# Batched cross-attention followed by a routed mixture-of-experts feed-forward layer

A Trainium2 kernel in raw Bass, and a series of changes to it. Each change is traced through the code, then its result is given.

The kernel walks the batch in groups of `GB` = 4 and runs one program per engine queue, ordered only by counting semaphores. In the first pass `x` is normalised and projected, queries and keys are packed by DMA into `packed`, and each of the 8 units of a group goes through scores, maxima, transposed scores, exponent and values. The attention output plus residual collects in `xb`, double-buffered by `n % 2`, and is stored to the DRAM scratch `x2_dram`. The second pass loads those rows back with `ffn_load`, normalises them, routes each token to an expert and runs the expert layers, reusing `xb`, `packed` and `pT`. Most buffers are reused only after a wait on the semaphore that counts their last reader.

## The inputs

The reference program's inputs, by name, type and shape:

~~~text
x: float32 [128, 128, 256]
ctx_1024: float32 [128, 128, 256]
L0_xattn_wq_w: float32 [256, 256]
L0_xattn_wq_b: float32 [256]
L0_xattn_wk_w: float32 [256, 256]
L0_xattn_wk_b: float32 [256]
L0_xattn_wv_w: float32 [256, 256]
L0_xattn_wv_b: float32 [256]
L0_xattn_wo_w: float32 [256, 256]
L0_xattn_wo_b: float32 [256]
L0_ffn_Wg: float32 [8, 256]
L0_ffn_ln_scale: float32 [8, 256]
L0_ffn_ln_bias: float32 [8, 256]
L0_ffn_W1: float32 [8, 256, 64]
L0_ffn_b1: float32 [8, 64]
L0_ffn_W2: float32 [8, 64, 256]
L0_ffn_b2: float32 [8, 256]
~~~

## The kernel

This version passes the check below. Parts that the changes do not touch are left out, as marked.

~~~python
from contextlib import ExitStack
import concourse.bass as bass
from concourse import mybir
F32 = mybir.dt.float32
F32R = mybir.dt.float32r
BF16 = mybir.dt.bfloat16
ALU = mybir.AluOpType
ACT = mybir.ActivationFunctionType
AX_X = mybir.AxisListType.X
P = 128
EPS = 1e-5
FAR = -float(2**30)
def at(per_group, group, k):
    return group * per_group + k
def wait(engine, semaphore, value):
    if value > 0:
        engine.wait_ge(semaphore, value)
def xattn_moe(nc, x, ctx_in, wq, bq, wk, bk, wv, bv, wo, bo, wg, ln_s, ln_b, w1, b1, w2, b2, out):
    BATCH, T, D = x.shape
    E, _, HID = w1.shape
    DH = 16
    H = D // DH
    C = D // P
    HC = H // C
    GB = 4
    GT = GB * T
    GROUPS = BATCH // GB
    UNITS = GB * C
    MC = E * HID // P
    LAST = GROUPS - 1
    EC = P // HID
    assert T == P and D == 256 and GROUPS % 2 == 0 and GROUPS > 4 and GROUPS * GB == BATCH
    Q_PARTS = (0, 0, 0, 1, 1, 2)
    K_PARTS = (0, 1, 2, 0, 1, 0)
    NPROD = len(Q_PARTS)
    KP = NPROD * DH
    PACK = 16 * NPROD
    EP = 32
    HP = 2 * DH
    ITEMS = 10
    x_v = x.rearrange("(g b) t d -> g t b d", b=GB)
    c_v = ctx_in.rearrange("(g b) t d -> g t b d", b=GB)
    out_v = out.rearrange("(g b) t d -> g t b d", b=GB)
    x2_dram = nc.dram_tensor("x2_scratch", [BATCH, T, D], F32, kind="Internal").ap()
    x2_v = x2_dram.rearrange("(g b) t d -> g t b d", b=GB)
    with ExitStack() as stack:
        def sb(name, shape, dt=F32):
            return stack.enter_context(nc.sbuf_tensor(name, shape, dt))
        def sem(name):
            return stack.enter_context(nc.semaphore(name))
        ident = sb("ident", [P, P])
        ident_bf = sb("ident_bf", [P, P], BF16)
        ones_row = sb("ones_row", [1, P])
        far_sel = sb("far_sel", [E, MC * EC, HID], BF16)
        wqT, wkT, wvT, woT = ([sb(n + part, [P, C, D]) for part in ("_hi", "_lo")] for n in ("wqT", "wkT", "wvT", "woT"))
# ... lines 56 to 80 left out
        shift = sb("shift", [P, GB])
        eps = sb("eps", [P, GB])
        xn = sb("xn", [P, GB, D])
        xT = [sb("xT" + part, [P, C, GT]) for part in ("_hi", "_lo")]
        cT = [sb("cT" + part, [P, C, GT]) for part in ("_hi", "_lo")]
        z32 = [sb("q32", [P, C, GT]), sb("k32", [P, C, GT])]
        parts = [sb("q_parts", [P, 3, C, GT], BF16), sb("k_parts", [P, 3, C, GT], BF16)]
        packed = [[sb(f"{z}_packed{n}", [P, H, GT], BF16) for n in range(2)] for z in "qk"]
        v1 = [sb(f"v{n}", [P, GB, H, HP]) for n in range(2)]
        xb = [sb(f"xb{n}", [P, GB, D]) for n in range(2)]
        negmax = [sb(f"negmax{n}", [P, HC]) for n in range(2)]
        negmax_p = [sb(f"negmax_p{n}", [P, 2 * HC], BF16) for n in range(2)]
        negmaxT = [sb(f"negmaxT{n}", [2 * HC, P], BF16) for n in range(2)]
        pT = [sb(f"pT{n}", [P, HC * P]) for n in range(2)]
        w1s = pT[1][:].rearrange("p (c e h) -> p c e h", c=C, e=E)
        w2s = pT[0][:].rearrange("p (m d) -> p m d", m=MC)
        recip = sb("recip", [P, H])
        uvT = sb("uvT", [P, 512])
        attn = sb("attn", [P, H, DH])
        aT = [[sb(f"aT{n}{part}", [P, C, P]) for part in ("_hi", "_lo")] for n in range(2)]
        SPLIT = ((0, 0), (0, 1), (1, 0))
        def rows_of(packed_n):
            return packed_n[:, :, :].rearrange("p h t -> p (h t)").bitcast(F32).rearrange("p (m t) -> p m t", t=GT)
        hT_hi, hT_lo = ([rows_of(packed[0][n])[:, k * MC:(k + 1) * MC, :] for n in range(2)] for k in range(2))
        xhT_hi, xhT_lo = ([rows_of(packed[1][n])[:, k * C:(k + 1) * C, :] for n in range(2)] for k in range(2))
        xhT = z32
        hidden32 = [pT[m // 2][:, m % 2 * GT:(m % 2 + 1) * GT] for m in range(MC)]
        logitT = sb("logitT", [P, P])
        top = sb("top", [P, GB])
        hit = sb("hit", [P, GB, E])
        first = sb("first", [P, GB, E])
        onehot = sb("onehot", [P, GB, 3, EP], BF16)
        onehotT = [sb(f"onehotT{n}", [3 * EP, GT], BF16) for n in range(2)]
        offhotT = [sb(f"offhotT{n}", [3 * EP, GT], BF16) for n in range(2)]
        def psum(name, shape, dt=F32):
            return stack.enter_context(nc.psum_tensor(name, shape, dt))
# ... lines 117 to 124 left out
        def slot(m, j):
            return j * C + m
        Y_BANK = (0, 1, 0, 0)
        def y_ps(b):
            return pp_ps[Y_BANK[b]][:, 0:D]
        def later(n, u, units):
            n, u = n + (u + units) // UNITS, (u + units) % UNITS
            return (n, u) if n <= LAST else None
        s_small, s_w, s_wf = sem("small_loaded"), sem("weights_loaded"), sem("ffn_weights_loaded")
        s_const, s_wt, s_wtc = sem("constants"), sem("weight_transposed"), sem("weight_kept")
        s_b2z, s_wl, s_pad, s_bo = (sem(n) for n in ("b2_cleared", "weight_lo_done", "pad_rows_cleared", "bo_kept"))
        s_set, s_pc = sem("dve_setup"), sem("pool_constant_step")
        s_rowh = sem("bias_rows_by_head")
        ld_x, ld_c = [sem(f"x_loaded{n}") for n in range(2)], sem("ctx_loaded")
        st_x2 = [sem(f"x2_stored{n}") for n in range(2)]
        pk = [[sem(f"{z}_packed_done{n}") for n in range(2)] for z in "qk"]
        s_bn, s_mv, s_ve, s_nm, s_rstd, s_shift, s_xn, s_xb = (sem(n) for n in (
            "bn_stats_done", "mean_var_done", "var_eps_done", "neg_mean_done", "rstd_done", "shift_done", "xn_done",
            "xb_done"))
        ld_mx = [sem(f"max_rows_loaded{n}") for n in range(2)]
        s_tl = sem("transposed_lo_done")
        s_pp, s_pe = sem("projection_in_psum"), sem("projection_kept")
        s_r, s_mid, s_lo = sem("remainder_done"), sem("mid_done"), sem("lo_done")
        s_s, s_red, s_hi, s_mp, s_mt, s_mte, s_st, s_exp, s_pv, s_rc, s_nrm = (sem(n) for n in (
            "scores_ready", "max_done", "max_hi_done", "max_parts_done", "max_transposed", "max_kept",
            "scoresT_ready", "exp_done", "pv_ready", "recip_done", "attn_normed"))
        s_uv, s_tpv = sem("pvT_kept"), sem("pv_transposed")
        s_at, s_ath, s_ate = sem("attn_transposed"), sem("attnT_hi_done"), sem("attnT_kept")
        s_y, s_x2 = sem("wo_ready"), sem("x2_done")
        CONSTS = 4 + E + 1 + 2 + 1 + 1
        SETUP_DVE = C + 7 + 4
        SLICES = [((1, 5),), ((1, 6),), ((1, 7),), ((1, 8),), ((1, 9),), ((2, 0), (2, 1)), ((2, 2), (2, 3)), ((2, 4),)]
        def turned_at(n, u):
            n, b = (n, u // 2 - 1 - (u + 1) % 2) if u > 2 else (n - 1, GB - 2 + (u + 1) // 2)
            return (n, b) if n >= 0 else None
        NR = 3 * C + MC
        def by_head(t):
            return t.rearrange("p c (m d h) -> p (c m) h d", m=C, h=HC)
        def in_bank(ps, by_heads):
            return ps[:].rearrange("p (k h d) -> p k h d", k=C * C, h=HC) if by_heads else ps[:]
        weight_banks = []
        for dst in (wqT, wkT):
            weight_banks.append((by_head(dst[0][:]).bitcast(F32R), C * D, True))
        for dst in (wvT, woT):
            weight_banks.append((dst[0][:].rearrange("p c d -> p (c d)").bitcast(F32R), C * D, False))
        BANKS = len(weight_banks) + 2
        f_ld = [sem(f"ffn_x2_loaded{n}") for n in range(2)]
# ... lines 172 to 177 left out
        f_hh, f_hl, f_xh, f_xl, f_cp = (sem("ffn_" + n) for n in (
            "hidden_hi_done", "hidden_lo_done", "xhatT_hi_done", "xhatT_lo_done", "x2_copied"))
        f_gl, f_gle = sem("ffn_logitsT_in_psum"), sem("ffn_logitsT_kept")
        GK = 5
        tr_ps = pp_ps
# ... lines 183 to 185 left out
        g_ps = t_ps[:, P:P + GB * EP].rearrange("p (b e) -> p b e", e=EP)[:, :, 0:E]
        onehotT_ps = pv_ps[0:3 * EP, 0:GT // 2].bitcast(BF16)
        def ffn_load(sp, n):
            src = x2_v[n]
            wait(sp, f_xn, at(GB, n - 2, GB))
            wait(sp, f_cp, at(1, n - 2, 1))
            sp.dma_start(xin[n % 2][:], src).then_inc(f_ld[n % 2], 16)
        def ffn_sync(sp):
            def store(n):
                dst = out_v[n]
                sp.wait_ge(f_out, at(GB, n, GB))
                sp.dma_start(dst, xb[n % 2][:]).then_inc(f_st[n % 2], 16)
            def group(n):
                if n + 2 <= LAST:
                    ffn_load(sp, n + 2)
                store(n)
            for n in range(GROUPS):
                group(n)
            for n in range(2):
                sp.wait_ge(f_st[n], 8 * GROUPS)
        def ffn_pool(pool):
            g = nc.gpsimd
            def norm(n):
                one = at(1, n, 1)
                pool.wait_ge(f_mv, at(GB, n, GB))
                g.tensor_tensor(ve[:], mv[:, :, 1], eps[:], ALU.add).then_inc(f_v1, 1)
                pool.wait_ge(f_v1, one)
                g.tensor_tensor(rstd[:], ve[:], neg_half[:], ALU.pow).then_inc(f_r1, 1)
                pool.wait_ge(f_r1, one)
                g.tensor_tensor(ve[:], mv[:, :, 1], rstd[:], ALU.mult).then_inc(f_v2, 1)
                pool.wait_ge(f_v2, one)
                g.tensor_tensor(rstd2[:], ve[:], rstd[:], ALU.mult).then_inc(f_v3, 1)
                pool.wait_ge(f_v3, one)
                g.tensor_tensor(ve[:], rstd2[:], eps[:], ALU.add).then_inc(f_v4, 1)
                pool.wait_ge(f_v4, one)
                g.tensor_tensor(rstd2[:], ve[:], neg_half[:], ALU.pow).then_inc(f_r2, 1)
                pool.wait_ge(f_r2, one)
                g.tensor_tensor(rstd[:], rstd[:], rstd2[:], ALU.mult).then_inc(f_r12, 1)
            def lo_of_xT(n):
                pool.wait_ge(f_xh, at(C, n, C))
                g.tensor_tensor(xhT_lo[n % 2][:, 1, :].bitcast(F32R), xhT[n % 2][:, 1, :], xhT_hi[n % 2][:, 1, :],
                                ALU.subtract).then_inc(f_xl, 1)
            norm(0)
            norm(1)
            lo_of_xT(0)
            def group(n):
                more = n < LAST
                if n + 2 <= LAST:
                    norm(n + 2)
                if more:
                    lo_of_xT(n + 1)
            for n in range(GROUPS):
                group(n)
        def ffn_act(act):
            a = nc.scalar
            def keep_xT(n, c):
                act.wait_ge(f_tr, at(C, n, c + 1))
                a.copy(xhT[n % 2][:, c, :], tr_ps[c][:]).then_inc(f_tre, 1)
            def keep_onehot(n):
                act.wait_ge(f_ot, at(1, n, 1))
                a.activation(offhotT[n % 2][:], onehotT_ps, ACT.Copy, bias=-1.0).then_inc(f_ote, 1)
            def gelu(n, m):
                act.wait_ge(f_h, at(MC, n, m + 1))
                wait(act, f_hl, at(MC, n - 1, m + 1))
                a.activation(hidden32[m], h_ps[m % 2], ACT.Gelu, bias=c1[:, m:m + 1]).then_inc(f_he, 1)
            def copy(n):
                act.wait_ge(f_ld[n % 2], (n // 2 + 1) * 16)
                wait(act, f_st[n % 2], (n // 2) * 16)
                a.copy(xb[n % 2][:], xin[n % 2][:]).then_inc(f_cp, 1)
            for c in range(C):
                keep_xT(0, c)
            act.wait_ge(st_x2[0], 8 * GROUPS)
            copy(0)
            def group(n):
                keep_onehot(n)
                for m in range(MC):
                    gelu(n, m)
                    if m == 1:
                        a.copy(onehotT[n % 2][:], onehotT_ps)
                    if m == 1 and n < LAST:
                        if n == 0:
                            act.wait_ge(st_x2[1], 8 * GROUPS)
                        copy(n + 1)
                if n < LAST:
                    for c in range(C):
                        keep_xT(n + 1, c)
            for n in range(GROUPS):
                group(n)
        def ffn_stats_of(dve, n):
            v = nc.vector
            dve.wait_ge(f_ld[n % 2], (n // 2 + 1) * 16)
# ... lines 277 to 309 left out
            def keep_logits(n):
                dve.wait_ge(f_gl, at(1, n, 1))
                v.tensor_copy(logitT[:], gT_ps).then_inc(f_gle, 1)
            def add(n, b):
                dve.wait_ge(f_y, at(GB, n, b + 1))
                if b == 0:
                    dve.wait_ge(f_cp, at(1, n, 1))
                xr = xb[n % 2][:, b, :]
                v.tensor_tensor(xr, xr, o_ps[b % 2], ALU.add).then_inc(f_out, 1)
            def split_hidden(n, m):
                dve.wait_ge(f_he, at(MC, n, m + 1))
                hi, lo = hT_hi[n % 2][:, m, :], hT_lo[n % 2][:, m, :]
                v.tensor_copy(hi.bitcast(F32R), hidden32[m]).then_inc(f_hh, 1)
                dve.wait_ge(f_hh, at(MC, n, m + 1))
                v.tensor_tensor(lo.bitcast(F32R), hidden32[m], hi, ALU.subtract).then_inc(f_hl, 1)
# ... lines 325 to 334 left out
            def group(n):
                more = n < LAST
                if more:
                    ffn_normalise(dve, n + 1)
                for m in range(MC):
                    split_hidden(n, m)
                if n + 2 <= LAST:
                    ffn_stats_of(dve, n + 2)
                add(n, 0)
                if more:
                    split_xT(n + 1)
                add(n, 1)
                if more:
                    keep_logits(n + 1)
                add(n, 2)
                if more:
                    route(n + 1)
                add(n, 3)
            for n in range(GROUPS):
                group(n)
        def ffn_pe(pe):
# ... lines 356 to 371 left out
            def turn_logits(n):
                pe.wait_ge(f_gle, at(1, n, 1))
                t.transpose(t_ps[:, P:2 * P], logitT[:], ident[:]).then_inc(f_g, 1)
            def turn_onehot(n):
                pe.wait_ge(f_gk, at(GK, n, GK))
                wait(pe, f_ote, at(1, n, 0))
                for b in range(GB):
                    mm = t.transpose(onehotT_ps[:, b * T:(b + 1) * T], onehot[:, b, :, :], ident_bf[:])
                mm.then_inc(f_ot, 1)
# ... lines 381 to 391 left out
            def mask(n, m):
                if m == 0:
                    pe.wait_ge(f_ote, at(1, n, 1))
                t.matmul(h_ps[m % 2], far_sel[:, EC * m:EC * (m + 1), :], offhotT[n % 2][0:E, :],
                         start=False, stop=True).then_inc(f_h, 1)
            def output(n, b):
# ... lines 398 to 400 left out
                for m in range(MC):
                    if b == 0:
                        pe.wait_ge(f_hl, at(MC, n, m + 1))
                    for k, (h, w) in enumerate(((hT_hi, w2_hi), (hT_hi, w2_lo), (hT_lo, w2_hi))):
                        t.matmul(o, h[n % 2][:, m, tok].bitcast(F32R), w[:, m, :].bitcast(F32R),
                                 start=(m == 0 and k == 0), stop=False)
                t.matmul(o, onehotT[n % 2][:, tok], b2p[:], start=False, stop=True).then_inc(f_y, 1)
            pe.wait_ge(s_x2, GROUPS * GB)
            for c in range(C):
                turn(0, c)
            gate(0)
            turn_logits(0)
            def group(n):
                more = n < LAST
                hidden(n, 0)
                turn_onehot(n)
                hidden(n, 1)
                mask(n, 0)
                mask(n, 1)
                for m in range(2, MC):
                    hidden(n, m)
                    mask(n, m)
                if more:
                    for c in range(C):
                        turn(n + 1, c)
                for b in range(GB):
                    output(n, b)
                    if b == 1 and more:
                        gate(n + 1)
                    if b == 2 and more:
                        turn_logits(n + 1)
            for n in range(GROUPS):
                group(n)
        def set_one_rows(engine, n):
            engine.memset(packed[1][n][KP:KP + 2, :, :].rearrange("p h t -> p (h t)"), 1.0).then_inc(s_pad, 1)
        block = stack.enter_context(nc.Block())
        @block.sync
        def _(sp):
            def load_x(g):
                src = x_v[g]
                wait(sp, s_xb, at(1, g - 2, 1))
                sp.dma_start(xin[g % 2][:], src).then_inc(ld_x[g % 2], 16)
            def load_c(g):
                wait(sp, s_pp, at(ITEMS, g - 1, 4))
                sp.dma_start(cin[:], c_v[g]).then_inc(ld_c, 16)
            def store_x2(g):
                dst = x2_v[g]
                wait(sp, s_x2, at(GB, g, GB))
                sp.dma_start(dst, xb[g % 2][:]).then_inc(st_x2[g % 2], 16)
            def pack(g, z, part):
                if part == 0:
                    sp.wait_ge(s_pe, at(ITEMS, g, 6 + 2 * z))
                elif part == 1:
                    sp.wait_ge(s_mid, at(2, g, z + 1))
                else:
                    sp.wait_ge(s_lo, at(2, g, z + 1))
                for i, which in enumerate((Q_PARTS, K_PARTS)[z]):
                    if which == part:
                        sp.dma_start(packed[z][g % 2][i:KP:NPROD, :, :].rearrange("d (h c) t -> d h (c t)", c=C),
                                     parts[z][:, part, :, :].rearrange("p c t -> p (c t)")).then_inc(pk[z][g % 2], 16)
            def load_max(n, u):
                tok = slice(u // C * T, (u // C + 1) * T)
                sp.wait_ge(s_mte, at(UNITS, n, u + 1))
                sp.dma_start(packed[0][n % 2][KP:KP + 2, u % C:H:C, tok], negmaxT[u % 2][:]).then_inc(ld_mx[u % 2], 16)
            for v, t in ((wq, xn[:, 0:C, :]), (wk, xn[:, C:2 * C, :]),
                         (wv, z32[0][:, 0, :].rearrange("p (c d) -> p c d", c=C)),
                         (wo, z32[0][:, 1, :].rearrange("p (c d) -> p c d", c=C))):
                sp.dma_start(t, v.rearrange("(c p) d -> p c d", p=P)).then_inc(s_w, 16)
            load_x(0)
            load_c(0)
            for n, v in enumerate((bq, bk, bv)):
                sp.dma_start(rows[n * C:(n + 1) * C, :], v.rearrange("(c p) -> c p", p=P)).then_inc(s_small, 16)
            sp.dma_start(rows[3 * C:3 * C + MC, :], b1.rearrange("(m e) h -> m (e h)", e=EC)).then_inc(s_small, 16)
# ... lines 474 to 479 left out
            for c in range(C):
                sp.dma_start(w1s[:, c, :, :], w1[:, c * P:(c + 1) * P, :].rearrange("e p h -> p e h")).then_inc(s_wf, 16)
            sp.dma_start(w2s, w2.rearrange("e h d -> (e h) d").rearrange("(m p) d -> p m d", p=P)).then_inc(s_wf, 16)
            load_x(1)
            load_c(1)
            for part in range(3):
                for z in range(2):
                    pack(0, z, part)
            load_x(2)
            for u in range(2):
                load_max(0, u)
            def group(g):
                if g + 2 <= LAST:
                    load_c(g + 2)
                if later(g, 0, 2):
                    load_max(*later(g, 0, 2))
                if g < LAST:
                    pack(g + 1, 0, 0)
                if later(g, 1, 2):
                    load_max(*later(g, 1, 2))
                if g < LAST:
                    pack(g + 1, 0, 1)
                if later(g, 2, 2):
                    load_max(*later(g, 2, 2))
                if g < LAST:
                    pack(g + 1, 0, 2)
                    pack(g + 1, 1, 0)
                if g > 0:
                    store_x2(g - 1)
                if later(g, 3, 2):
                    load_max(*later(g, 3, 2))
                if g < LAST:
                    pack(g + 1, 1, 1)
                if later(g, 4, 2):
                    load_max(*later(g, 4, 2))
                if g < LAST:
                    pack(g + 1, 1, 2)
                if later(g, 5, 2):
                    load_max(*later(g, 5, 2))
                if g + 3 <= LAST:
                    load_x(g + 3)
                if later(g, 6, 2):
                    load_max(*later(g, 6, 2))
                if later(g, 7, 2):
                    load_max(*later(g, 7, 2))
            for n in range(GROUPS):
                group(n)
            for n in range(2):
                sp.wait_ge(s_xb, GROUPS - 1 + n)
                sp.wait_ge(st_x2[n], 16)
                ffn_load(sp, n)
            store_x2(LAST)
            for n in range(2):
                sp.wait_ge(st_x2[n], 8 * GROUPS)
            ffn_sync(sp)
        @block.gpsimd
        def _(pool):
            g = nc.gpsimd
            g.memset(ident[:], 0.0).then_inc(s_pc, 1)
            g.memset(far_sel[:], 0.0).then_inc(s_pc, 1)
            g.memset(neg_half[:], -0.5).then_inc(s_const, 1)
            g.memset(eps[:], EPS).then_inc(s_const, 1)
            g.memset(neg_one[:], -1.0).then_inc(s_const, 1)
            g.memset(ones_row[:], 1.0).then_inc(s_const, 1)
            for e in range(E):
                g.memset(rank[:, e:e + 1], float(E - e)).then_inc(s_const, 1)
            pool.wait_ge(s_pc, 2)
            g.affine_select(out=ident[:], in_=ident[:], compare_op=ALU.not_equal, fill=1.0, base=0,
                            pattern=[[-1, P]], channel_multiplier=1).then_inc(s_pc, 1)
            g.affine_select(out=far_sel[:], in_=far_sel[:], compare_op=ALU.not_equal, fill=-FAR, base=0,
                            pattern=[[-1, MC * EC], [0, HID]], channel_multiplier=1).then_inc(s_const, 1)
            for n in range(2):
                g.memset(v1[n][:], 1.0).then_inc(s_const, 1)
            pool.wait_ge(s_pc, 3)
            g.tensor_copy(ident_bf[:], ident[:]).then_inc(s_const, 1)
            def norm(n):
                pool.wait_ge(s_mv, at(GB, n, GB))
                g.tensor_tensor(ve[:], mv[:, :, 1], eps[:], ALU.add).then_inc(s_ve, 1)
                wait(pool, s_xn, at(GB, n - 1, GB))
                pool.wait_ge(s_ve, at(1, n, 1))
                g.tensor_tensor(rstd[:], ve[:], neg_half[:], ALU.pow).then_inc(s_rstd, 1)
                g.tensor_tensor(neg_mean[:], mv[:, :, 0], neg_one[:], ALU.mult).then_inc(s_nm, 1)
                pool.wait_ge(s_rstd, at(1, n, 1))
                pool.wait_ge(s_nm, at(1, n, 1))
                g.tensor_tensor(shift[:], neg_mean[:], rstd[:], ALU.mult).then_inc(s_shift, 1)
            def lo(n, z):
                pool.wait_ge(s_mid, at(2, n, z + 1))
                g.tensor_tensor(parts[z][:, 2, :, :], z32[z][:], parts[z][:, 1, :, :], ALU.subtract).then_inc(s_lo, 1)
            def residual(n):
                pool.wait_ge(s_xn, at(GB, n, GB))
                wait(pool, st_x2[n % 2], (n // 2) * 16)
                for b in range(GB):
                    last = g.tensor_tensor(xb[n % 2][:, b, :], xin[n % 2][:, b, :], bo_all[:], ALU.add)
                last.then_inc(s_xb, 1)
            norm(0)
            pool.wait_ge(s_bo, 1)
            residual(0)
            norm(1)
            for z in range(2):
                lo(0, z)
            def group(n):
                if n < LAST:
                    lo(n + 1, 0)
                if n + 2 <= LAST:
                    norm(n + 2)
                if n < LAST:
                    lo(n + 1, 1)
                    residual(n + 1)
            for n in range(GROUPS):
                group(n)
            ffn_pool(pool)
        @block.scalar
        def _(act):
            a = nc.scalar
            def keep_max(n, u):
                act.wait_ge(s_mt, at(UNITS, n, u + 1))
                wait(act, ld_mx[u % 2], 16 * at(UNITS // 2, n, u // 2))
                a.copy(negmaxT[u % 2][:], maxT_ps).then_inc(s_mte, 1)
            def keep_pvT(n, b):
                act.wait_ge(s_pv, at(UNITS, n, C * (b + 1)))
                wait(act, s_tpv, at(GB, n, b))
                a.copy(uvT[:], pv_ps[:]).then_inc(s_uv, 1)
            def item(n, k):
                act.wait_ge(s_pp, at(ITEMS, n, k + 1))
                ps = pp_ps[k % 2]
                if k < 4:
                    last = a.copy((xT, cT)[k // 2][0][:, k % 2, :].bitcast(F32R), ps[:])
                elif k < 8:
                    z, m = (k - 4) // 2, k % 2
                    if m == 0:
                        wait(act, pk[z][(n - 1) % 2], ((n - 1) // 2 + 1) * PACK)
                    bias = cols[:, z * C + m:z * C + m + 1]
                    last = a.activation(parts[z][:, 0, m, :], ps[:], ACT.Identity, bias=bias)
                else:
                    b = 2 * (k - 8)
                    last = a.copy(v1[n % 2][:, b:b + 2, :, 0:DH],
                                  ps[:].rearrange("p (b h d) -> p b h d", b=2, d=DH))
                last.then_inc(s_pe, 1)
            def normalise(n):
                act.wait_ge(s_shift, at(1, n, 1))
                wait(act, s_pp, at(ITEMS, n - 1, 2))
                for b in range(GB):
                    a.activation(xn[:, b, :], xin[n % 2][:, b, :], ACT.Identity, bias=shift[:, b:b + 1],
                                 scale=rstd[:, b:b + 1]).then_inc(s_xn, 1)
            def keep_attn(n, b):
                act.wait_ge(s_at, at(GB, n, b + 1))
                wait(act, s_y, at(GB, n, b - 1))
                a.copy(aT[b % 2][0][:].bitcast(F32R), attnT_ps.rearrange("p (c t) -> p c t", c=C)).then_inc(s_ath, 1)
            def mid(n, z):
                act.wait_ge(s_r, at(4, n, 2 * z + 2))
                a.copy(parts[z][:, 1, :, :], z32[z][:]).then_inc(s_mid, 1)
            def exp(n, u):
                act.wait_ge(s_st, at(UNITS, n, u + 1))
                wait(act, s_pv, at(UNITS, n, u - 1))
                a.activation(pT[u % 2][:], st_ps[:], ACT.Exp, scale=DH ** -0.5).then_inc(s_exp, 1)
            for k, (dst, width, by_heads) in enumerate(weight_banks):
                act.wait_ge(s_wt, k + 1)
                a.copy(dst, in_bank(pp_ps[k % 2], by_heads)).then_inc(s_wtc, 1)
            act.wait_ge(s_small, 16 * 11)
            a.copy(rows_h[:].rearrange("r (d h) -> r d h", h=HC),
                   rows[0:2 * C, :].rearrange("r (h d) -> r d h", h=HC)).then_inc(s_rowh, 1)
            act.wait_ge(s_wt, 5)
            a.copy(cols[:, 0:2 * C], pp_ps[0][:, NR:NR + 2 * C])
            a.copy(cols[:, 2 * C:NR], pp_ps[0][:, 2 * C:NR]).then_inc(s_wtc, 1)
            act.wait_ge(s_wt, 6)
            a.copy(ecols[:].rearrange("p c e -> p (c e)"), pp_ps[1][:, 0:C * 3 * E]).then_inc(s_wtc, 1)
            act.wait_ge(s_bo, 1)
            normalise(0)
            for k in range(ITEMS):
                item(0, k)
                if k == 6:
                    mid(0, 0)
                    normalise(1)
            mid(0, 1)
            for k in range(5):
                item(1, k)
            act.wait_ge(s_set, SETUP_DVE)
            for u in range(2):
                keep_max(0, u)
            def group(n):
                more, more2 = n < LAST, n + 2 <= LAST
                for u in range(UNITS):
                    nxt = later(n, u, 2)
                    done = turned_at(n, u)
                    if done and u % 2 == 0:
                        keep_attn(*done)
                    if done and u % 2 == 1:
                        keep_pvT(*done)
                    exp(n, u)
                    if more and u == 1:
                        mid(n + 1, 0)
                    if more and u == 3:
                        mid(n + 1, 1)
                    if more2 and u == 4:
                        normalise(n + 2)
                    if more and u % 2 == 0 and u < 4:
                        item(n + 1, 5 + u)
                    if more2 and u == 5:
                        item(n + 2, 0)
                    if more2 and u == 6:
                        item(n + 2, 2)
                    if nxt:
                        keep_max(*nxt)
                    if more and u == 1:
                        item(n + 1, 6)
                    if more and u == 3:
                        item(n + 1, 8)
                    if more and u == 4:
                        item(n + 1, 9)
                    if more2 and u == 5:
                        item(n + 2, 1)
                    if more2 and u == 6:
                        item(n + 2, 3)
                    if more2 and u == 7:
                        item(n + 2, 4)
            for n in range(GROUPS):
                group(n)
            keep_attn(LAST, GB - 2)
            keep_pvT(LAST, GB - 1)
            keep_attn(LAST, GB - 1)
            ffn_act(act)
        @block.vector
        def _(dve):
            v = nc.vector
            step = [0]
            def setup(ins):
                step[0] += 1
                ins.then_inc(s_set, 1)
                dve.wait_ge(s_set, step[0])
            def stats_of(n, b):
                if b == 0:
                    dve.wait_ge(ld_x[n % 2], (n // 2 + 1) * 16)
                wait(dve, s_mv, at(GB, n - 1, b + 1))
                v.bn_stats(stats[:, b, :], xin[n % 2][:, b, :]).then_inc(s_bn, 1)
            def mean_of(n, b):
                dve.wait_ge(s_bn, at(GB, n, b + 1))
                if b == 0:
                    wait(dve, s_shift, at(1, n - 1, 1))
                v.bn_aggr(mv[:, b, :], stats[:, b, :]).then_inc(s_mv, 1)
# ... lines 719 to 725 left out
            def maxima(n, u):
                dve.wait_ge(s_s, at(UNITS, n, u + 1))
                v.tensor_reduce(negmax[u % 2][:], s_ps[:].rearrange("p (h s) -> p h s", s=P), AX_X, ALU.max,
                                negate=True).then_inc(s_red, 1)
                dve.wait_ge(s_red, at(UNITS, n, u + 1))
                wait(dve, s_mt, at(UNITS, n, u - 1))
                v.tensor_tensor(negmax_p[u % 2][:, 0:HC], negmax[u % 2][:], negmax[u % 2][:], ALU.max).then_inc(s_hi, 1)
                dve.wait_ge(s_hi, at(UNITS, n, u + 1))
                v.tensor_tensor(negmax_p[u % 2][:, HC:2 * HC], negmax[u % 2][:], negmax_p[u % 2][:, 0:HC],
                                ALU.subtract).then_inc(s_mp, 1)
            def norm(n, b):
                dve.wait_ge(s_tpv, at(GB, n, b + 1))
                v.reciprocal(recip[:], pv[:, :, DH]).then_inc(s_rc, 1)
                dve.wait_ge(s_rc, at(GB, n, b + 1))
                wait(dve, s_at, at(GB, n, b))
                v.tensor_tensor(attn[:], pv[:, :, 0:DH], recip[:].unsqueeze(2).broadcast_to([P, H, DH]),
                                ALU.mult).then_inc(s_nrm, 1)
            def rest_of_attn(n, b):
                dve.wait_ge(s_ath, at(GB, n, b + 1))
                hi, lo = aT[b % 2]
                v.tensor_tensor(lo[:].bitcast(F32R), attnT_ps.rearrange("p (c t) -> p c t", c=C), hi[:],
                                ALU.subtract).then_inc(s_ate, 1)
            def lower(n, k):
                hi, lo = (xT, cT)[k // 2]
                dve.wait_ge(s_pe, at(ITEMS, n, k + 1))
                v.tensor_tensor(lo[:, k % 2, :].bitcast(F32R), pp_ps[k % 2][:], hi[:, k % 2, :],
                                ALU.subtract).then_inc(s_tl, 1)
            def residual(n, b):
                dve.wait_ge(s_y, at(GB, n, b + 1))
                if b == 0:
                    dve.wait_ge(s_xb, at(1, n, 1))
                xr = xb[n % 2][:, b, :]
                v.tensor_tensor(xr, xr, y_ps(b), ALU.add).then_inc(s_x2, 1)
            v.memset(b2f[:], 0.0).then_inc(s_b2z, 1)
            v.memset(onehot[:].rearrange("p b k e -> p (b k e)"), 0.0).then_inc(s_const, 1)
# ... lines 761 to 814 left out
            def group(n):
                more, more2 = n < LAST, n + 2 <= LAST
                for u in range(UNITS):
                    done = turned_at(n, u)
                    if more and u < 4:
                        remainder(n + 1, 4 + u)
                    if later(n, u, 2):
                        maxima(*later(n, u, 2))
                    if more2 and u < 3:
                        stats_of(n + 2, u + 1)
                    if n + 3 <= LAST and u == 7:
                        stats_of(n + 3, 0)
                    if done and u % 2 == 0:
                        rest_of_attn(*done)
                    if done and u % 2 == 1:
                        norm(*done)
                    if more2 and u < 3:
                        mean_of(n + 2, u + 1)
                    if n + 3 <= LAST and u == 7:
                        mean_of(n + 3, 0)
                    if more2 and u == 5:
                        lower(n + 2, 0)
                        lower(n + 2, 1)
                    if more2 and u == 6:
                        lower(n + 2, 2)
                    if more2 and u == 7:
                        lower(n + 2, 3)
                    if done and u % 2 == 0:
                        residual(*done)
                    if not more and u == 5:
                        ffn_stats_of(dve, 0)
                    if not more and u == 6:
                        dve.wait_ge(s_pp, ITEMS * (GROUPS - 1) + 2)
                        ffn_normalise(dve, 0)
                    if not more and u == 7:
                        ffn_stats_of(dve, 1)
# ... lines 851 to 859 left out
        def _(pe):
            t = nc.tensor
            def scores(n, u):
                b, m = u // C, u % C
                tok = slice(b * T, (b + 1) * T)
                if u == 0:
                    for z in range(2):
                        pe.wait_ge(pk[z][n % 2], (n // 2 + 1) * PACK)
                wait(pe, s_red, at(UNITS, n, u))
                for j in range(HC):
                    mm = t.matmul(s_ps[:, j * P:(j + 1) * P], packed[0][n % 2][0:KP, slot(m, j), tok],
                                  packed[1][n % 2][0:KP, slot(m, j), tok], start=True, stop=True)
                mm.then_inc(s_s, 1)
            def turn_max(n, u):
                pe.wait_ge(s_mp, at(UNITS, n, u + 1))
                wait(pe, s_mte, at(UNITS, n, u))
                done = turned_at(n, u - 2) if u > 1 else turned_at(n - 1, u + UNITS - 2)
                if done and u % 2 == 0:
                    pe.wait_ge(s_ate, at(GB, *done) + 1)
                t.transpose(maxT_ps, negmax_p[u % 2][:], ident_bf[:]).then_inc(s_mt, 1)
            def turn_attn(n, b, kept):
                pe.wait_ge(s_nrm, at(GB, n, b + 1))
                if kept:
                    pe.wait_ge(s_mte, at(UNITS, *kept) + 1)
                for c in range(C):
                    mm = t.transpose(attnT_ps[:, c * P:(c + 1) * P], attn[:, c * HC:(c + 1) * HC, :], ident[:])
                mm.then_inc(s_at, 1)
            def scoresT(n, u):
                b, m = u // C, u % C
                tok = slice(b * T, (b + 1) * T)
                pe.wait_ge(ld_mx[u % 2], 16 * (at(UNITS // 2, n, u // 2) + 1))
                wait(pe, s_exp, at(UNITS, n, u))
                for j in range(HC):
                    mm = t.matmul(st_ps[:, j * P:(j + 1) * P], packed[1][n % 2][0:KP + 2, slot(m, j), tok],
                                  packed[0][n % 2][0:KP + 2, slot(m, j), tok], start=True, stop=True)
                mm.then_inc(s_st, 1)
            def values(n, u):
                b, m = u // C, u % C
                pe.wait_ge(s_exp, at(UNITS, n, u + 1))
                if m == 0:
                    wait(pe, s_nrm, at(GB, n, b))
# ... lines 901 to 908 left out
            def turn_pv(n, b):
                pe.wait_ge(s_uv, at(GB, n, b + 1))
                for k in range(4):
                    mm = t.transpose(pv_ps[:, k * P:(k + 1) * P], uvT[:, k * P:(k + 1) * P], ident[:])
                mm.then_inc(s_tpv, 1)
            def project_out(n, b):
                pe.wait_ge(s_ath, at(GB, n, b + 1))
                wait(pe, s_x2, at(GB, n, b))
                if b == 0 and n + 1 <= LAST:
                    pe.wait_ge(s_pe, at(ITEMS, n + 1, 9))
# ... lines 919 to 931 left out
            def item(n, k):
                ps = pp_ps[k % 2]
                if k == 0:
                    pe.wait_ge(s_xn, at(GB, n, GB))
                if k == 2:
                    pe.wait_ge(ld_c, at(16, n, 16))
                wait(pe, s_pe, at(ITEMS, n, k - 1))
                if 2 <= k < 6:
                    pe.wait_ge(s_tl, at(4, n, k - 1))
                if k >= 6:
                    pe.wait_ge(s_r, at(4, n, k - 5))
                if k in (0, 3, 6, 8):
                    wait(pe, s_x2, at(GB, n - 2, {0: 1, 3: 2, 6: 3, 8: 4}[k]))
                if k < 4:
                    for b in range(GB):
                        mm = t.transpose(ps[:, b * T:(b + 1) * T],
                                         (xn, cin)[k // 2][:, b, k % 2 * P:(k % 2 + 1) * P], ident[:])
                elif k < 8:
                    w, src = ((wqT, xT), (wkT, cT))[(k - 4) // 2]
                    for c in range(C):
                        for i, j in SPLIT:
                            mm = t.matmul(ps[:], w[i][:, c, k % 2 * P:(k % 2 + 1) * P].bitcast(F32R),
                                          src[j][:, c, :].bitcast(F32R),
                                          start=(c == 0 and i == j), stop=(c == C - 1 and i == 1))
                else:
                    for b in range(2):
                        tok = (2 * (k - 8) + b) * T
                        for c in range(C):
                            for i, j in SPLIT:
                                mm = t.matmul(ps[:, b * D:(b + 1) * D], cT[i][:, c, tok:tok + T].bitcast(F32R),
                                              wvT[j][:, c, :].bitcast(F32R),
                                              start=(c == 0 and i == j), stop=(c == C - 1 and i == 1))
                mm.then_inc(s_pp, 1)
            def items(n, u, which):
                for ahead, k in SLICES[u][which]:
                    if n + ahead <= LAST:
                        item(n + ahead, k)
# ... lines 969 to 1045 left out
            def group(n):
                for u in range(0, UNITS, 2):
                    even(n, u)
                    odd(n, u + 1)
# ... lines 1050 to 1057 left out
_INS = ['x', 'ctx_1024'] + ['L0_xattn_' + n for n in ('wq_w', 'wq_b', 'wk_w', 'wk_b', 'wv_w', 'wv_b', 'wo_w', 'wo_b')] + \
    ['L0_ffn_' + n for n in ('Wg', 'ln_scale', 'ln_bias', 'W1', 'b1', 'W2', 'b2')]
def kernel(**inputs):
# ... lines 1061 to 1066 left out
    for name in _INS:
        a = _np.ascontiguousarray(inputs[name])
        arrays[f"in_{name}_dram"] = a
        args.append(nc.dram_tensor(f"in_{name}_dram", a.shape, _mybir.dt.from_np(a.dtype), kind="ExternalInput").ap())
    shape = inputs["x"].shape
    args.append(nc.dram_tensor("out_0_dram", shape, _mybir.dt.float32, kind="ExternalOutput").ap())
# ... lines 1073 to 1076 left out
~~~

## The check

Each version is built for the chip and then run in the instruction-level simulator with its race detector on. The run must end, and the outputs must be finite and agree with the reference within bounds. A version can fail by a data race (a PSUM bank conflict among them), a semaphore race, a deadlock, NaN or inf, wrong values, a read of memory that it has not written, or a refusal by the build. The simulator fills memory that was never written with NaN and refuses most reads of bytes that still belong to an earlier tile.

## Change 1, to the kernel above

~~~diff
--- before.py
+++ after.py
@@ -43,6 +43,7 @@
     out_v = out.rearrange("(g b) t d -> g t b d", b=GB)
     x2_dram = nc.dram_tensor("x2_scratch", [BATCH, T, D], F32, kind="Internal").ap()
     x2_v = x2_dram.rearrange("(g b) t d -> g t b d", b=GB)
+    x2_rows = x2_dram.rearrange("a t d -> (a t) d")
     with ExitStack() as stack:
         def sb(name, shape, dt=F32):
             return stack.enter_context(nc.sbuf_tensor(name, shape, dt))
@@ -87,6 +88,7 @@
         parts = [sb("q_parts", [P, 3, C, GT], BF16), sb("k_parts", [P, 3, C, GT], BF16)]
         packed = [[sb(f"{z}_packed{n}", [P, H, GT], BF16) for n in range(2)] for z in "qk"]
         v1 = [sb(f"v{n}", [P, GB, H, HP]) for n in range(2)]
+        row_of = sb("row_of", [P, GB], mybir.dt.uint32)
         xb = [sb(f"xb{n}", [P, GB, D]) for n in range(2)]
         negmax = [sb(f"negmax{n}", [P, HC]) for n in range(2)]
         negmax_p = [sb(f"negmax_p{n}", [P, 2 * HC], BF16) for n in range(2)]
@@ -141,6 +143,7 @@
         s_bn, s_mv, s_ve, s_nm, s_rstd, s_shift, s_xn, s_xb = (sem(n) for n in (
             "bn_stats_done", "mean_var_done", "var_eps_done", "neg_mean_done", "rstd_done", "shift_done", "xn_done",
             "xb_done"))
+        s_row = sem("row_numbers_done")
         ld_mx = [sem(f"max_rows_loaded{n}") for n in range(2)]
         s_tl = sem("transposed_lo_done")
         s_pp, s_pe = sem("projection_in_psum"), sem("projection_kept")
@@ -203,7 +206,7 @@
                 group(n)
             for n in range(2):
                 sp.wait_ge(f_st[n], 8 * GROUPS)
-        def ffn_pool(pool):
+        def ffn_pool(pool, store_x2):
             g = nc.gpsimd
             def norm(n):
                 one = at(1, n, 1)
@@ -227,6 +230,7 @@
                                 ALU.subtract).then_inc(f_xl, 1)
             norm(0)
             norm(1)
+            store_x2(LAST)
             lo_of_xT(0)
             def group(n):
                 more = n < LAST
@@ -254,7 +258,7 @@
                 a.copy(xb[n % 2][:], xin[n % 2][:]).then_inc(f_cp, 1)
             for c in range(C):
                 keep_xT(0, c)
-            act.wait_ge(st_x2[0], 8 * GROUPS)
+            act.wait_ge(st_x2[0], 8 * GB * GROUPS)
             copy(0)
             def group(n):
                 keep_onehot(n)
@@ -504,8 +508,6 @@
                 if g < LAST:
                     pack(g + 1, 0, 2)
                     pack(g + 1, 1, 0)
-                if g > 0:
-                    store_x2(g - 1)
                 if later(g, 3, 2):
                     load_max(*later(g, 3, 2))
                 if g < LAST:
@@ -526,11 +528,10 @@
                 group(n)
             for n in range(2):
                 sp.wait_ge(s_xb, GROUPS - 1 + n)
-                sp.wait_ge(st_x2[n], 16)
+                sp.wait_ge(st_x2[n], 16 * GB)
                 ffn_load(sp, n)
-            store_x2(LAST)
             for n in range(2):
-                sp.wait_ge(st_x2[n], 8 * GROUPS)
+                sp.wait_ge(st_x2[n], 8 * GB * GROUPS)
             ffn_sync(sp)
         @block.gpsimd
         def _(pool):
@@ -567,19 +568,29 @@
                 g.tensor_tensor(parts[z][:, 2, :, :], z32[z][:], parts[z][:, 1, :, :], ALU.subtract).then_inc(s_lo, 1)
             def residual(n):
                 pool.wait_ge(s_xn, at(GB, n, GB))
-                wait(pool, st_x2[n % 2], (n // 2) * 16)
+                wait(pool, st_x2[n % 2], (n // 2) * 16 * GB)
                 for b in range(GB):
                     last = g.tensor_tensor(xb[n % 2][:, b, :], xin[n % 2][:, b, :], bo_all[:], ALU.add)
                 last.then_inc(s_xb, 1)
+            def store_x2(n):
+                wait(pool, s_x2, at(GB, n, GB))
+                for b in range(GB):
+                    g.indirect_dma_start(x2_rows, bass.IndirectOffsetOnAxis(ap=row_of[:, b:b + 1], axis=0),
+                                         xb[n % 2][:, b, :], None,
+                                         element_offset=n * GT * D).then_inc(st_x2[n % 2], 16)
+            g.iota(row_of[:], [[T, GB]], base=0, channel_multiplier=1).then_inc(s_row, 1)
             norm(0)
             pool.wait_ge(s_bo, 1)
             residual(0)
             norm(1)
             for z in range(2):
                 lo(0, z)
+            pool.wait_ge(s_row, 1)
             def group(n):
                 if n < LAST:
                     lo(n + 1, 0)
+                if n > 0:
+                    store_x2(n - 1)
                 if n + 2 <= LAST:
                     norm(n + 2)
                 if n < LAST:
@@ -587,7 +598,7 @@
                     residual(n + 1)
             for n in range(GROUPS):
                 group(n)
-            ffn_pool(pool)
+            ffn_pool(pool, store_x2)
         @block.scalar
         def _(act):
             a = nc.scalar
~~~

The change moves the storing of `x2` from the sync queue to row-indexed scatter DMAs on the gpsimd queue, four per group, and rescales waits on `st_x2`. Two things are to be checked: whether every wait on `st_x2`, those in `ffn_act` included, covers all stores that read the `xb` buffer about to be overwritten, and whether `row_of` with `element_offset` addresses the rows that `ffn_load` reads.

Each `store_x2(n)` on gpsimd issues four scatters that add 16 to `st_x2[n % 2]`, so a group adds 64 and each semaphore ends at 32 × `GROUPS`. `residual(n)` waits for `(n // 2) * 16 * GB`, and `copy(0)` stands behind `8 * GB * GROUPS`. Before `copy(1)` the line is `act.wait_ge(st_x2[1], 8 * GROUPS)`, a quarter of the total.

`LAST` is odd, so its scatters read `xb[1]` and lift `st_x2[1]` from 32 × `GROUPS` − 64 to the end. With `GROUPS > 4`, 8 × `GROUPS` lies below that start. `copy(1)` also waits for `f_ld[1]`, but sync issues that load before its own full wait. The Trainium skill's page "DMA: Bandwidth & Descriptors" lets only the full count show that a DMA has ended, so `copy(1)` can overwrite `xb[1]` under those reads.

`row_of[p, b]` is p + 128b, and `n * GT * D` elements are 512n rows. That is token p of batch 4n + b, as `x2_v[n]` reads it, so the addresses agree. The race on `xb[1]` decides.

Verdict: it fails with a data race.

Result: the version failed with a data race.

~~~text
RaceCondition: Single-core race (core 0)
WRITE(xb1) without proper synchronization with prior op READ(xb1) that updates x2_stored1 to 976, but this WRITE only waited on x2_stored1 >= 960. The prior op is SDMA packets on SWDGE queue 0 (qPoolDynamic) engines 0,1,2,3,4,5,6,7,8,9,10,11,12,13,14,15 (#124 on engine 0).
Prior Instruction I-2517 :  PL DMACopy out=[dt.float32@x2_scratch_set:[[256, 16384], [1, 256]]] in=[dt.float32@xb1_set:[[1024, 128], [1, 256]], dt.uint32@row_of_set:[[4, 128], [1, 1]], R[Pool_last_index_2515]] queue=qPoolDynamic mode=Copy oob_is_err=True cce_op=AluOpType.bypass single_packet=False ant_dge_precooked=False  update:S[x2_stored1]+=16
[cut]
~~~

## Change 2, to the kernel above

~~~diff
--- before.py
+++ after.py
@@ -458,10 +458,6 @@
                     if which == part:
                         sp.dma_start(packed[z][g % 2][i:KP:NPROD, :, :].rearrange("d (h c) t -> d h (c t)", c=C),
                                      parts[z][:, part, :, :].rearrange("p c t -> p (c t)")).then_inc(pk[z][g % 2], 16)
-            def load_max(n, u):
-                tok = slice(u // C * T, (u // C + 1) * T)
-                sp.wait_ge(s_mte, at(UNITS, n, u + 1))
-                sp.dma_start(packed[0][n % 2][KP:KP + 2, u % C:H:C, tok], negmaxT[u % 2][:]).then_inc(ld_mx[u % 2], 16)
             for v, t in ((wq, xn[:, 0:C, :]), (wk, xn[:, C:2 * C, :]),
                          (wv, z32[0][:, 0, :].rearrange("p (c d) -> p c d", c=C)),
                          (wo, z32[0][:, 1, :].rearrange("p (c d) -> p c d", c=C))):
@@ -486,42 +482,24 @@
                 for z in range(2):
                     pack(0, z, part)
             load_x(2)
-            for u in range(2):
-                load_max(0, u)
             def group(g):
                 if g + 2 <= LAST:
                     load_c(g + 2)
-                if later(g, 0, 2):
-                    load_max(*later(g, 0, 2))
                 if g < LAST:
                     pack(g + 1, 0, 0)
-                if later(g, 1, 2):
-                    load_max(*later(g, 1, 2))
                 if g < LAST:
                     pack(g + 1, 0, 1)
-                if later(g, 2, 2):
-                    load_max(*later(g, 2, 2))
                 if g < LAST:
                     pack(g + 1, 0, 2)
                     pack(g + 1, 1, 0)
                 if g > 0:
                     store_x2(g - 1)
-                if later(g, 3, 2):
-                    load_max(*later(g, 3, 2))
                 if g < LAST:
                     pack(g + 1, 1, 1)
-                if later(g, 4, 2):
-                    load_max(*later(g, 4, 2))
                 if g < LAST:
                     pack(g + 1, 1, 2)
-                if later(g, 5, 2):
-                    load_max(*later(g, 5, 2))
                 if g + 3 <= LAST:
                     load_x(g + 3)
-                if later(g, 6, 2):
-                    load_max(*later(g, 6, 2))
-                if later(g, 7, 2):
-                    load_max(*later(g, 7, 2))
             for n in range(GROUPS):
                 group(n)
             for n in range(2):
@@ -595,6 +573,10 @@
                 act.wait_ge(s_mt, at(UNITS, n, u + 1))
                 wait(act, ld_mx[u % 2], 16 * at(UNITS // 2, n, u // 2))
                 a.copy(negmaxT[u % 2][:], maxT_ps).then_inc(s_mte, 1)
+            def load_max(n, u):
+                tok = slice(u // C * T, (u // C + 1) * T)
+                act.wait_ge(s_mte, at(UNITS, n, u + 1))
+                act.dma_start(packed[0][n % 2][KP:KP + 2, u % C:H:C, tok], negmaxT[u % 2][:]).then_inc(ld_mx[u % 2], 16)
             def keep_pvT(n, b):
                 act.wait_ge(s_pv, at(UNITS, n, C * (b + 1)))
                 wait(act, s_tpv, at(GB, n, b))
@@ -656,6 +638,7 @@
             act.wait_ge(s_set, SETUP_DVE)
             for u in range(2):
                 keep_max(0, u)
+                load_max(0, u)
             def group(n):
                 more, more2 = n < LAST, n + 2 <= LAST
                 for u in range(UNITS):
@@ -680,6 +663,7 @@
                         item(n + 2, 2)
                     if nxt:
                         keep_max(*nxt)
+                        load_max(*nxt)
                     if more and u == 1:
                         item(n + 1, 6)
                     if more and u == 3:
~~~

The change moves `load_max` and all its calls from the sync queue to the scalar queue, each call directly after its `keep_max`. Two things are to be checked: whether each `load_max` writes its rows of `packed[0]` only after the earlier `scoresT` reads of them have ended, and whether the waits left on the sync and scalar queues can all be met in their new order.

`load_max(n, u)` writes partitions 96 and 97 of `packed[0][n % 2]`, last read by `scoresT(n - 2, u)`, 16 units back. Past the first two units its `s_mte` wait counts a `keep_max` copy that stands on the scalar queue behind the `exp` two units back, which waited for that unit's `s_st`. Matmuls complete in program order (the Trainium skill, "TensorE: Matmul & The Clock Gate"), so the older reads have ended. Its source is ordered by `s_mte`, and `keep_max` refills `negmaxT[u % 2]` only after `ld_mx` counts all earlier loads of that parity.

The sync queue only loses waits. `pack(g + 1, 0, 0)` keeps its wait for `s_pe`, raised by `item(g + 1, 5)`, which scalar issues after `exp(g, 0)`. That `exp` waited for `s_st` ≥ 8g + 1, past every read of group g − 1.

On scalar, each new `s_mte` wait is met by the copy just before it. Each `ld_mx` wait needs a load issued two units earlier on the same queue. `scoresT` needs a load that depends on `keep_max` alone, so no circle forms.

Verdict: it passes the check.

Result: the version passed the check.

## Change 3, to the kernel above

~~~diff
--- before.py
+++ after.py
@@ -43,6 +43,7 @@
     out_v = out.rearrange("(g b) t d -> g t b d", b=GB)
     x2_dram = nc.dram_tensor("x2_scratch", [BATCH, T, D], F32, kind="Internal").ap()
     x2_v = x2_dram.rearrange("(g b) t d -> g t b d", b=GB)
+    x2_rows = x2_dram.rearrange("a t d -> (a t) d")
     with ExitStack() as stack:
         def sb(name, shape, dt=F32):
             return stack.enter_context(nc.sbuf_tensor(name, shape, dt))
@@ -87,6 +88,7 @@
         parts = [sb("q_parts", [P, 3, C, GT], BF16), sb("k_parts", [P, 3, C, GT], BF16)]
         packed = [[sb(f"{z}_packed{n}", [P, H, GT], BF16) for n in range(2)] for z in "qk"]
         v1 = [sb(f"v{n}", [P, GB, H, HP]) for n in range(2)]
+        row_of = sb("row_of", [P, GB], mybir.dt.uint32)
         xb = [sb(f"xb{n}", [P, GB, D]) for n in range(2)]
         negmax = [sb(f"negmax{n}", [P, HC]) for n in range(2)]
         negmax_p = [sb(f"negmax_p{n}", [P, 2 * HC], BF16) for n in range(2)]
@@ -141,6 +143,7 @@
         s_bn, s_mv, s_ve, s_nm, s_rstd, s_shift, s_xn, s_xb = (sem(n) for n in (
             "bn_stats_done", "mean_var_done", "var_eps_done", "neg_mean_done", "rstd_done", "shift_done", "xn_done",
             "xb_done"))
+        s_row = sem("row_numbers_done")
         ld_mx = [sem(f"max_rows_loaded{n}") for n in range(2)]
         s_tl = sem("transposed_lo_done")
         s_pp, s_pe = sem("projection_in_psum"), sem("projection_kept")
@@ -203,7 +206,7 @@
                 group(n)
             for n in range(2):
                 sp.wait_ge(f_st[n], 8 * GROUPS)
-        def ffn_pool(pool):
+        def ffn_pool(pool, store_x2):
             g = nc.gpsimd
             def norm(n):
                 one = at(1, n, 1)
@@ -227,6 +230,7 @@
                                 ALU.subtract).then_inc(f_xl, 1)
             norm(0)
             norm(1)
+            store_x2(LAST)
             lo_of_xT(0)
             def group(n):
                 more = n < LAST
@@ -254,7 +258,7 @@
                 a.copy(xb[n % 2][:], xin[n % 2][:]).then_inc(f_cp, 1)
             for c in range(C):
                 keep_xT(0, c)
-            act.wait_ge(st_x2[0], 8 * GROUPS)
+            act.wait_ge(st_x2[0], 8 * GB * GROUPS)
             copy(0)
             def group(n):
                 keep_onehot(n)
@@ -264,7 +268,7 @@
                         a.copy(onehotT[n % 2][:], onehotT_ps)
                     if m == 1 and n < LAST:
                         if n == 0:
-                            act.wait_ge(st_x2[1], 8 * GROUPS)
+                            act.wait_ge(st_x2[1], 8 * GB * GROUPS)
                         copy(n + 1)
                 if n < LAST:
                     for c in range(C):
@@ -443,10 +447,6 @@
             def load_c(g):
                 wait(sp, s_pp, at(ITEMS, g - 1, 4))
                 sp.dma_start(cin[:], c_v[g]).then_inc(ld_c, 16)
-            def store_x2(g):
-                dst = x2_v[g]
-                wait(sp, s_x2, at(GB, g, GB))
-                sp.dma_start(dst, xb[g % 2][:]).then_inc(st_x2[g % 2], 16)
             def pack(g, z, part):
                 if part == 0:
                     sp.wait_ge(s_pe, at(ITEMS, g, 6 + 2 * z))
@@ -504,8 +504,6 @@
                 if g < LAST:
                     pack(g + 1, 0, 2)
                     pack(g + 1, 1, 0)
-                if g > 0:
-                    store_x2(g - 1)
                 if later(g, 3, 2):
                     load_max(*later(g, 3, 2))
                 if g < LAST:
@@ -526,11 +524,10 @@
                 group(n)
             for n in range(2):
                 sp.wait_ge(s_xb, GROUPS - 1 + n)
-                sp.wait_ge(st_x2[n], 16)
+                sp.wait_ge(st_x2[n], 16 * GB)
                 ffn_load(sp, n)
-            store_x2(LAST)
             for n in range(2):
-                sp.wait_ge(st_x2[n], 8 * GROUPS)
+                sp.wait_ge(st_x2[n], 8 * GB * GROUPS)
             ffn_sync(sp)
         @block.gpsimd
         def _(pool):
@@ -567,19 +564,29 @@
                 g.tensor_tensor(parts[z][:, 2, :, :], z32[z][:], parts[z][:, 1, :, :], ALU.subtract).then_inc(s_lo, 1)
             def residual(n):
                 pool.wait_ge(s_xn, at(GB, n, GB))
-                wait(pool, st_x2[n % 2], (n // 2) * 16)
+                wait(pool, st_x2[n % 2], (n // 2) * 16 * GB)
                 for b in range(GB):
                     last = g.tensor_tensor(xb[n % 2][:, b, :], xin[n % 2][:, b, :], bo_all[:], ALU.add)
                 last.then_inc(s_xb, 1)
+            def store_x2(n):
+                wait(pool, s_x2, at(GB, n, GB))
+                for b in range(GB):
+                    g.indirect_dma_start(x2_rows, bass.IndirectOffsetOnAxis(ap=row_of[:, b:b + 1], axis=0),
+                                         xb[n % 2][:, b, :], None,
+                                         element_offset=n * GT * D).then_inc(st_x2[n % 2], 16)
+            g.iota(row_of[:], [[T, GB]], base=0, channel_multiplier=1).then_inc(s_row, 1)
             norm(0)
             pool.wait_ge(s_bo, 1)
             residual(0)
             norm(1)
             for z in range(2):
                 lo(0, z)
+            pool.wait_ge(s_row, 1)
             def group(n):
                 if n < LAST:
                     lo(n + 1, 0)
+                if n > 0:
+                    store_x2(n - 1)
                 if n + 2 <= LAST:
                     norm(n + 2)
                 if n < LAST:
@@ -587,7 +594,7 @@
                     residual(n + 1)
             for n in range(GROUPS):
                 group(n)
-            ffn_pool(pool)
+            ffn_pool(pool, store_x2)
         @block.scalar
         def _(act):
             a = nc.scalar
~~~

The change replaces the sync queue's `store_x2` with four row-indexed scatter DMAs per group on the gpsimd queue and multiplies the `st_x2` thresholds by `GB`. Two things are to be checked: whether gpsimd's wait on `s_x2` inside `group` can always be met without work queued behind it, and whether the `st_x2` waits guard every reuse of `xb` and every `ffn_load`.

In gpsimd's `group(n)`, `store_x2(n - 1)` waits for `s_x2` ≥ 4n. Vector supplies it by `residual(n - 1, 3)` at `u` = 2 of its `group(n)`, since `turned_at(n, 2)` is (n − 1, 3). Behind the wait stand `norm(n + 2)`, `lo(n + 1, 1)` and `residual(n + 1)`. `norm(n + 2)` serves scalar's `normalise` at `u == 4`, after `keep_attn(n - 1, 3)`, and vector's `mean_of(n + 3, 0)` at `u == 7`. `lo(n + 1, 1)` needs `mid(n + 1, 1)`, which needs the `remainder` at `u` = 3. `residual(n + 1)` reuses the buffer that the store reads. Nothing queued behind is needed for the wait.

Four scatters add 64 per group, so each semaphore ends at 32 × `GROUPS`, which is `8 * GB * GROUPS`. `residual(n)` waits for 64 per earlier group of its parity, and both `copy(0)` and `copy(1)` wait for the total. The first two `ffn_load` calls wait for 64; `store_x2(2)` and `store_x2(3)` cannot fill that count, because `residual(2)` and `residual(3)` waited for it first. Later loads follow sync's full waits.

Verdict: it passes the check.

Result: the version passed the check.

## Change 4, on top of change 3

~~~diff
--- before.py
+++ after.py
@@ -447,6 +447,10 @@
             def load_c(g):
                 wait(sp, s_pp, at(ITEMS, g - 1, 4))
                 sp.dma_start(cin[:], c_v[g]).then_inc(ld_c, 16)
+            def store_x2(g):
+                dst = x2_v[g]
+                wait(sp, s_x2, at(GB, g, GB))
+                sp.dma_start(dst, xb[g % 2][:]).then_inc(st_x2[g % 2], 16)
             def pack(g, z, part):
                 if part == 0:
                     sp.wait_ge(s_pe, at(ITEMS, g, 6 + 2 * z))
@@ -504,6 +508,8 @@
                 if g < LAST:
                     pack(g + 1, 0, 2)
                     pack(g + 1, 1, 0)
+                if g > 0:
+                    store_x2(g - 1)
                 if later(g, 3, 2):
                     load_max(*later(g, 3, 2))
                 if g < LAST:
@@ -524,10 +530,11 @@
                 group(n)
             for n in range(2):
                 sp.wait_ge(s_xb, GROUPS - 1 + n)
-                sp.wait_ge(st_x2[n], 16 * GB)
+                sp.wait_ge(st_x2[n], 16)
                 ffn_load(sp, n)
+            store_x2(LAST)
             for n in range(2):
-                sp.wait_ge(st_x2[n], 8 * GB * GROUPS)
+                sp.wait_ge(st_x2[n], 8 * GROUPS)
             ffn_sync(sp)
         @block.gpsimd
         def _(pool):
~~~

The change restores `store_x2` and its calls on the sync queue with their former `st_x2` thresholds, while the gpsimd scatters and their thresholds stay. Two things are to be checked: whether each threshold on `st_x2` implies that the stores it guards have landed, and whether the writes of `x2_dram` by the two queues are ordered against each other and against `ffn_load`.

The gpsimd scatters add 4 × 16 per group to `st_x2[n % 2]`, and sync's restored store adds 16, so a group now adds 80. `residual(2)` waits for 64, which four of the five DMAs can supply, and sync's `ffn_load(0)` waits for 16, one DMA's worth. These counts do not imply that the stores have landed.

For group 0, sync waits by `wait(sp, s_x2, at(GB, g, GB))` for 4 and writes `x2_v[0]`. Gpsimd waits for the same 4 and writes rows p + 128b for b = 0 to 3, the same 512 rows. Neither waits on `st_x2[0]` first, and the Trainium skill's page "DMA: Bandwidth & Descriptors" orders DMAs only by a waited semaphore. The two writes of `x2_dram` race.

Both copy the same bytes of `xb[0]`, so either order of the two writes would leave the same rows, but the check counts unordered writes of the same bytes as a race. The short thresholds are a second fault, and a real one, but gpsimd reaches `residual(2)` only after `store_x2(0)`, `norm(3)` and `lo(2, 1)`, so the clash of writes is met first.

Verdict: it fails with a data race.

Result: the version failed with a data race.

~~~text
RaceCondition: Single-core race (core 0)
WRITE(x2_scratch) without proper synchronization with prior op WRITE(x2_scratch) that updates x2_stored0 to 16, but this WRITE only waited on x2_stored0 >= 0. Both are SDMA packets (numbered per (queue, engine) ring, over the whole run, in the order their producers registered them): prior is packet #0 on SWDGE queue 0 (qPoolDynamic) engine 0; current is packets on HWDGE queue of SP (qSPDynamicHW) engines 0,1,2,3,4,5,6,7,8,9,10,11,12,13,14,15 (#72 on engine 0): different DMA queues, and nothing but a waited semaphore orders packets across queues. Remedy: wait the earlier DMA's semaphore before  [cut]
[cut]
~~~
